# A change to a kernel

A Trainium2 kernel in raw Bass. Each change is traced through the code before it is run; then its result is given, and at the end why.

## The inputs

From the reference program:

~~~python
kernel_name = 'mk_conv_attn_hybrid_d2_conv_nchw128_8ac8be'
~~~

The reference program's inputs, by name, type and shape:

~~~text
x: float32 [4, 128, 64, 64]
L0_conv_mask: float32 [4, 1, 256, 256]
L1_attn_W_qkv: float32 [128, 384]
L1_attn_b_qkv: float32 [384]
L1_attn_W_proj: float32 [128, 128]
L1_attn_b_proj: float32 [128]
L1_ffn_gate_w: float32 [64, 128]
L1_ffn_gate_b: float32 [64]
L1_ffn_weight1: float32 [64, 129, 512]
L1_ffn_weight2: float32 [64, 513, 128]
~~~

## The kernel

This version passes the check below. Parts that the changes do not touch are left out, as marked.

~~~python
import concourse.bass as bass
from concourse import mybir
from contextlib import ExitStack
f32 = mybir.dt.float32
f32r = mybir.dt.float32r
ALU = mybir.AluOpType
ACT = mybir.ActivationFunctionType
AX = mybir.AxisListType
P = 128
NIMG = 4
IMG = 64
TOK = IMG * IMG
NT = TOK // P
BANK = 512
NC = TOK // BANK
H = 4
D = 32
G = 4
LOW = 32
LOC = LOW * LOW
PAD = LOW + 2
LT = LOC // P
ROWS = P // LOW
E = 64
HID = 512
HC = HID // P
GN_EPS, LN_EPS, PATCH_EPS = 1e-5, 1e-5, 1e-4
SCALE0 = 10.0
SCALE1 = float(P) ** -0.5
# ... lines 30 to 36 stand in the diff
NEG = E // EG
WBUFS = 4
LANES = P // EG
def slot_of(u):
    return 1 if u == 2 * NT - 1 else u % 3
def split_rows(ap):
    return ap.rearrange("p (q t) c -> p q t c", t=LT)
def tile_order(ap):
    return ap.rearrange("p (t q c) -> p q t c", q=ROWS, c=LOW)
def build(nc, x, mask, w_qkv, b_qkv, w_proj, b_proj, gate_w, gate_b, w1, w2, out):
    ctx = ExitStack()
    sems = {}
    def sem(name):
        if name not in sems:
            sems[name] = ctx.enter_context(nc.semaphore(name))
        return sems[name]
# ... lines 53 to 55 left out
    with ctx:
        def sb(name, shape, dt=f32):
            return ctx.enter_context(nc.sbuf_tensor(name, shape, dt))
        for n in ("load", "consts", "chain_pool", "chain_dve", "chain_act", "tr", "ready_a", "ready_b", "ready_c",
                  "ready_d", "ready_e", "ready_f", "ready_g", "ready_h", "store", "mm_a", "mm_b", "mm_c", "mm_d",
                  "free_a", "free_b", "free_c", "free_d", "exp_done", "scores_done", "pv_done", "sum_dve", "sum_pool",
                  "move", "misc_pe", "misc_free", "ln_tr", "ln_raw", "ln_var", "ln_log", "ln_exp", "ln_norm",
                  "ln_back", "ln_out"):
            sem(n)
        t_d = nc.dram_tensor("t_scratch", [NIMG, P, TOK], f32, kind="Internal").ap()
        sel_d = nc.dram_tensor("sel_scratch", [NIMG, E, TOK], f32, kind="Internal").ap()
        ps = ctx.enter_context(nc.psum_tensor("ps", [P, 8, BANK], f32))
        ident = sb("ident", [P, P])
# ... lines 69 to 74 left out
        wgT = sb("wgT", [P, E])
# ... lines 76 to 78 left out
        bg = sb("bg", [E, 1])
# ... lines 80 to 83 left out
        poolT = sb("poolT", [P, E, NIMG])
        bounded = sb("bounded", [1, 1], mybir.dt.int32)
        X = sb("X", [P, TOK])
        def newton_rsqrt(dve, chain, y, w, t):
            chain(nc.vector.tensor_tensor(t, y, y, ALU.mult))
            chain(nc.vector.tensor_tensor(t, t, w, ALU.mult))
            chain(nc.vector.tensor_scalar(t, t, -0.5, 1.5, ALU.mult, ALU.add))
            chain(nc.vector.tensor_tensor(y, y, t, ALU.mult))
# ... lines 92 to 98 left out
        with ExitStack() as tmp:
            wqkv = tmp.enter_context(nc.sbuf_tensor("wqkv", [P, 3 * P], f32))
            bqkv = tmp.enter_context(nc.sbuf_tensor("bqkv", [P, 3 * P], f32))
            gw = tmp.enter_context(nc.sbuf_tensor("gw", [E, P], f32))
# ... lines 103 to 105 left out
            with nc.Block() as block:
                @block.sync
                def _(sp):
                    sp.dma_start(wqkv[:], w_qkv).then_inc(sem("load"), 16)
                    sp.dma_start(bqkv[:], b_qkv.rearrange("(a n) -> a n", a=1).broadcast_to([P, 3 * P])).then_inc(sem("load"), 16)
                    sp.dma_start(gw[:], gate_w).then_inc(sem("load"), 16)
                    sp.dma_start(wp[:], w_proj).then_inc(sem("load"), 16)
                    b3 = b_qkv.rearrange("(p k) -> p k", k=3)
                    with nc.allow_non_contiguous_dma("128 bias values, once"):
                        sp.dma_start(bq[:], b3[:, 0:1]).then_inc(sem("load"), 16)
                        sp.dma_start(bk[:], b3[:, 1:2]).then_inc(sem("load"), 16)
                        sp.dma_start(bp[:], b_proj.rearrange("(p k) -> p k", k=1)).then_inc(sem("load"), 16)
                        sp.dma_start(bg[:], gate_b.rearrange("(p k) -> p k", k=1)).then_inc(sem("load"), 16)
                    sp.dma_start(mrow[:], mask[0:1, 0, :, :].rearrange("a (r s) c -> a r s c", s=8)[:, :, 0, :]).then_inc(sem("load"), 16)
                @block.gpsimd
                def _(pool):
                    chain = chain_of(pool, sem("chain_pool"))
                    chain(nc.gpsimd.memset(ident[:], 0.0))
                    chain(nc.gpsimd.affine_select(out=ident[:], in_=ident[:], compare_op=ALU.not_equal, fill=1.0,
# ... lines 125 to 137 left out
                def _(pe):
# ... lines 139 to 141 left out
                    nc.tensor.transpose(ps[:, 0, 0:E], gw[:], ident[0:E, 0:E]).then_inc(sem("tr"), 1)
# ... lines 143 to 147 left out
                def _(dve):
# ... lines 149 to 158 left out
                    nc.vector.tensor_copy(wgT[:], ps[:, 0, 0:E]).then_inc(sem("ready_a"), 1)
# ... lines 160 to 169 left out
        def ln_tensor(pe):
            for g in range(NC):
                if g >= 4:
                    pe.wait_ge(sem("ln_raw"), g - 3)
                for r in range(4):
                    j = 4 * g + r
                    last = nc.tensor.transpose(ps[:, g % 4, r * P:(r + 1) * P], X[:, j * P:(j + 1) * P], ident[:])
                last.then_inc(sem("ln_tr"), 1)
            return
        def ln_tensor_back(pe, tok):
            for g in range(NC):
# ... lines 181 to 183 left out
                for r in range(4):
                    last = nc.tensor.transpose(ps[:, 4 + g % 4, r * P:(r + 1) * P], tok[:, 4 * g + r, :], ident[:])
                last.then_inc(sem("ln_back"), 1)
        def ln_scalar(act, tok, wv_, yv_, xnT):
# ... lines 188 to 195 left out
            for g in range(NC):
                act.wait_ge(sem("ln_back"), g + 1)
                nc.scalar.activation(xnT[:, g * BANK:(g + 1) * BANK], ps[:, 4 + g % 4, :], ACT.Copy).then_inc(sem("ln_out"), 1)
        def ln_vector(dve, chain, tok, st, mv, w, y, t):
# ... lines 200 to 204 left out
            for j in range(NT):
# ... lines 206 to 211 left out
            for g in range(NC):
                for r in range(4):
                    j = 4 * g + r
                    last = nc.vector.tensor_scalar(tok[:, j, :], tok[:, j, :], mv[:, j, 0:1], y[:, j:j + 1],
                                                   ALU.subtract, ALU.mult)
                last.then_inc(sem("ln_norm"), 1)
        with nc.Fori(0, NIMG) as b:
            contextual_attention(nc, sem, chain_of, newton_rsqrt, b, x, X, ps, ident, ones, gmat, mm, left, right)
            clear_all()
            with ExitStack() as big:
                def sbb(name, shape, dt=f32):
                    return big.enter_context(nc.sbuf_tensor(name, shape, dt))
                xnT = sbb("xnT", [P, TOK + BANK])
                KS = sbb("KS", [3 * D, H, TOK], f32r)
                V = sbb("V", [P, NT, P])
                with ExitStack() as tmp:
                    def sbt(name, shape, dt=f32):
                        return tmp.enter_context(nc.sbuf_tensor(name, shape, dt))
                    tok = sbt("tok", [P, NT, P])
                    st = sbt("st", [P, NT, 6])
                    mv = sbt("mv", [P, NT, 2])
                    w = sbt("w", [P, NT])
                    y = sbt("y", [P, NT])
                    t = sbt("t", [P, NT])
                    khi = sbt("khi", [P, TOK], f32r)
                    klo = sbt("klo", [P, TOK], f32r)
                    with nc.Block() as block:
                        @block.gpsimd
                        def _(pool):
                            nc.gpsimd.memset(xnT[:, TOK:TOK + BANK], 0.0).then_inc(sem("consts"), 1)
                        @block.tensor
                        def _(pe):
                            ln_tensor(pe)
                            ln_tensor_back(pe, tok)
                            for g in range(NC):
                                pe.wait_ge(sem("ln_out"), g + 1)
                                if g >= 2:
                                    pe.wait_ge(sem("free_a"), g - 1)
                                    pe.wait_ge(sem("free_b"), g - 1)
                                nc.tensor.matmul(ps[:, g % 2, :], wk[:], xnT[:, g * BANK:(g + 1) * BANK],
# ... lines 252 to 258 left out
                        def _(act):
                            ln_scalar(act, tok, w[:], y[:], xnT)
                            for g in range(NC):
                                act.wait_ge(sem("mm_a"), g + 1)
                                nc.scalar.activation(khi[:, g * BANK:(g + 1) * BANK], ps[:, g % 2, :], ACT.Identity, bias=bk[:]).then_inc(sem("ready_a"), 1)
                        @block.vector
                        def _(dve):
                            chain = chain_of(dve, sem("chain_dve"))
                            ln_vector(dve, chain, tok, st, mv, w, y, t)
                            for g in range(NC):
                                dve.wait_ge(sem("ready_a"), g + 1)
                                nc.vector.scalar_tensor_tensor(klo[:, g * BANK:(g + 1) * BANK], ps[:, g % 2, :], bk[:], khi[:, g * BANK:(g + 1) * BANK].bitcast(f32),
                                                               ALU.add, ALU.subtract).then_inc(sem("free_a"), 1)
                                dve.wait_ge(sem("mm_b"), g + 1)
                                nc.vector.tensor_tensor(V[:, 4 * g:4 * g + 4, :], ps[:, 2 + g % 2, :].rearrange("p (r n) -> p r n", n=P),
                                                        bv[:].rearrange("p (o n) -> p o n", o=1).broadcast_to([P, 4, P]),
                                                        ALU.add).then_inc(sem("free_b"), 1)
                        @block.sync
                        def _(sp):
                            for k in range(2):
                                half = slice(k * (TOK // 2), (k + 1) * (TOK // 2))
                                sp.wait_ge(sem("free_a"), (k + 1) * NC // 2)
                                move_parts(sp, sem("move"), KS[:, :, half], khi[:, half], klo[:, half], (0, 0, 1))
                            sp.wait_ge(sem("move"), 16 * MOVES * 2)
# ... lines 283 to 287 left out
                with nc.Else():
                    self_attention_with_maximum(nc, sem, clear_all, X, ps, ident, wq, bq, wk, bk, wp, bp, xnT, V)
                    clear_all()
            with ExitStack() as tmp:
                def sbt(name, shape, dt=f32):
                    return tmp.enter_context(nc.sbuf_tensor(name, shape, dt))
                tok = sbt("tok2", [P, NT, P])
                xnT = sbt("xnT2", [P, TOK])
                st = sbt("st2", [P, NT, 6])
                mv = sbt("mv2", [P, NT, 2])
                w = sbt("w2s", [P, NT])
                y = sbt("y2", [P, NT])
                t = sbt("t2", [P, NT])
                logit = sbt("logit", [E, TOK])
                prob = sbt("prob", [E, TOK])
                rest = sbt("rest", [E, TOK])
                top = sbt("top", [E, 8])
                nmax = sbt("nmax", [E, 1])
                zsum = sbt("zsum", [E, 1])
                rz = sbt("rzg", [E, 1])
                selT = sbt("selT", [P, NT, E])
                with nc.Block() as block:
                    @block.sync
                    def _(sp):
                        sp.dma_start(t_d[bass.ds(b, 1)].rearrange("a p n -> (a p) n"), X[:]).then_inc(sem("store"), 16)
                        sp.wait_ge(sem("ready_d"), 1)
                        sp.dma_start(sel_d[bass.ds(b, 1)].rearrange("a p n -> (a p) n"), rest[:]).then_inc(sem("store"), 16)
                        sp.wait_ge(sem("store"), 32)
                    @block.tensor
                    def _(pe):
# ... lines 318 to 323 left out
                        pe.wait_ge(sem("ready_d"), 1)
# ... lines 325 to 334 left out
                    def _(act):
                        ln_scalar(act, tok, w[:], y[:], xnT)
                        for g in range(NC):
                            act.wait_ge(sem("mm_a"), g + 1)
                            nc.scalar.activation(logit[:, g * BANK:(g + 1) * BANK], ps[0:E, g, :], ACT.Identity, bias=bg[:]).then_inc(sem("ready_a"), 1)
                        act.wait_ge(sem("ready_b"), 1)
                        nc.scalar.activation(prob[:], logit[:], ACT.Exp, bias=nmax[:], accum_out=zsum[:]).then_inc(sem("ready_c"), 1)
                        for k in range(4):
                            act.wait_ge(sem("mm_b"), k + 1)
                            nc.scalar.activation(selT[:, 8 * k:8 * k + 8, :], ps[:, k, :].rearrange("p (r n) -> p r n", n=E), ACT.Copy).then_inc(sem("ready_e"), 1)
                    @block.vector
                    def _(dve):
# ... lines 347 to 350 left out
                        nc.vector.tensor_scalar(nmax[:], nmax[:], -1.0, None, ALU.mult).then_inc(sem("ready_b"), 1)
# ... lines 352 to 356 left out
                        nc.vector.tensor_tensor(rest[:], prob[:], rest[:], ALU.subtract).then_inc(sem("ready_d"), 1)
                        dve.wait_ge(sem("mm_c"), 1)
                        nc.vector.tensor_copy(poolT[:, :, bass.ds(b, 1)], ps[:, 4, 0:E].rearrange("p (e o) -> p e o", o=1)).then_inc(sem("ready_f"), 1)
            clear_all()
        experts(nc, sem, ps, ident, poolT, X, t_d, sel_d, w1, w2, out)
def move_parts(sp, moved, stack, high, low, parts):
    for k, part in enumerate(parts):
        for h in range(H):
            src = (high, low)[part][h * D:(h + 1) * D, :].bitcast(f32)
            sp.dma_start(stack[k * D:(k + 1) * D, h, :].bitcast(f32), src).then_inc(moved, 16)
def contextual_attention(nc, sem, chain_of, newton_rsqrt, b, x, X, ps, ident, ones, gmat, mm, left, right):
    with ExitStack() as tmp:
        def sbt(name, shape, dt=f32):
            return tmp.enter_context(nc.sbuf_tensor(name, shape, dt))
# ... lines 371 to 382 left out
        rz = sbt("rz0", [P, LT])
# ... lines 384 to 397 left out
        with nc.Block() as block:
            @block.sync
            def _(sp):
                sp.dma_start(X[:], x[bass.ds(b, 1)].rearrange("a c h w -> (a c) (h w)")).then_inc(sem("load"), 16)
# ... lines 402 to 420 left out
            def _(dve):
# ... lines 422 to 428 left out
                nc.vector.scalar_tensor_tensor(ge2[:, 1:2], gmv[:, 0:1], gmv[:, 0:1], gmv[:, 1:2], ALU.mult, ALU.add).then_inc(sem("ready_a"), 1)
# ... lines 430 to 435 left out
                nc.vector.tensor_copy(t, v).then_inc(sem("ready_b"), 1)
# ... lines 437 to 441 left out
                nc.vector.tensor_tensor(sq[:, 1:1 + LOW, 1:1 + LOW], down, down, ALU.mult).then_inc(sem("ready_d"), 1)
# ... lines 443 to 461 left out
                def finish(pt):
                    dve.wait_ge(sem("exp_done"), pt + 1)
                    chain(nc.vector.reciprocal(rz[:, pt:pt + 1], zs[:, pt:pt + 1]))
                    if pt >= 2:
                        dve.wait_ge(sem("mm_d"), pt - 1)
                    nc.vector.tensor_scalar(diag[pt % 2][:], ident[:], rz[:, pt:pt + 1], None, ALU.mult)
                    nc.vector.tensor_tensor(e[pt % 2][:], e[pt % 2][:], mm[:], ALU.mult).then_inc(sem("free_b"), 1)
                def fold_columns(pt):
# ... lines 470 to 472 left out
                    for i, lanes in enumerate(([max(j - 1, 0) for j in range(LOW)], [min(j + 1, LOW - 1) for j in range(LOW)])):
# ... lines 474 to 476 left out
                        nc.vector.scalar_tensor_tensor(C[i][:, :, 1 + ROWS * pt:1 + ROWS * pt + ROWS, :], sh[:, :, :, 2 * i:2 * i + LOW],
                                                       keep[:], s[:, :, :, 1:1 + LOW], ALU.mult, ALU.add).then_inc(sem("free_d"), 1)
                for pt in range(LT):
# ... lines 480 to 485 left out
                    nc.vector.tensor_scalar(nmx[:, pt:pt + 1], nmx[:, pt:pt + 1], -1.0, None, ALU.mult).then_inc(sem("free_a"), 1)
# ... lines 487 to 493 left out
                dve.wait_ge(sem("misc_pe"), 1)
                for t in range(LT - 1, -1, -1):
                    for i in range(2):
                        if t < LT - 1:
                            dve.wait_ge(sem("sum_dve"), 2 * (LT - 1 - t) + i - 1)
                        above = C[i][:, t - 1, 0:PAD - 1, :] if t else nextq[i][:]
                        nc.vector.tensor_tensor(C[i][:, t, 1:PAD, :], C[i][:, t, 1:PAD, :], above, ALU.add).then_inc(sem("sum_dve"), 1)
                dve.wait_ge(sem("pv_done"), 1)
                for a in range(2):
                    for i in range(2):
                        for n in range(2):
                            half = xv[:, a + LOW * n:LOW * n + LOW:2, i:IMG:2]
                            nc.vector.scalar_tensor_tensor(half, ps[:, 4 * a + 2 * i + n, :].rearrange("p (r c) -> p r c", c=LOW), 0.25, half,
                                                           ALU.mult, ALU.add).then_inc(sem("ready_a"), 1)
            @block.tensor
            def _(pe):
                pe.wait_ge(sem("ready_a"), 1)
                nc.tensor.matmul(ps[:, 7, 0:2], gmat[:], ge2[:], start=True, stop=True).then_inc(sem("mm_a"), 1)
                pe.wait_ge(sem("ready_d"), 1)
# ... lines 513 to 517 left out
                def scores(pt):
                    if pt >= 2:
                        pe.wait_ge(sem("free_a"), pt - 1)
# ... lines 521 to 544 left out
                for n in range(NX):
# ... lines 546 to 548 left out
                    last = nc.tensor.transpose(ps[:, 4 + n // 4 % 4, (n % 4) * P:(n % 4 + 1) * P], xs[:, a, i, t * P:(t + 1) * P], ident[:])
# ... lines 550 to 558 left out
                pe.wait_ge(sem("free_a"), LT)
# ... lines 560 to 563 left out
                last.then_inc(sem("misc_pe"), 1)
                for t in range(LT - 1, -1, -1):
                    for i in range(2):
                        pe.wait_ge(sem("sum_dve"), 2 * (LT - 1 - t) + i + 1)
# ... lines 568 to 571 left out
                last.then_inc(sem("pv_done"), 1)
            @block.scalar
            def _(act):
                act.wait_ge(sem("ready_b"), 1)
# ... lines 576 to 579 left out
                for k, part in enumerate((low_hi, low_lo)):
                    for v in range(3):
                        nc.scalar.activation(shifted[k][v][:], part[:, :, v:v + LOW].bitcast(f32), ACT.Copy).then_inc(sem("ln_norm"), 1)
                for a in range(2):
                    tiles = LT + a
                    for i in range(2):
                        dst = xs[:, a, i, 0:tiles * P].rearrange("p (t q c) -> p t q c", q=ROWS, c=LOW)
                        for q in range(ROWS):
                            r0 = 2 * LT * q + 1 - a
                            ins = nc.scalar.activation(dst[:, :, q, :], xg[:, r0:r0 + 2 * tiles - 1:2, i:IMG:2], ACT.Copy)
# ... lines 590 to 603 left out
                for pt in range(LT + 1):
                    if pt < LT:
                        act.wait_ge(sem("free_a"), pt + 1)
# ... lines 607 to 621 left out
def bound_logits(nc, sem, chain_of, ps, ones, wq, wk, bq, bk, bounded):
    with ExitStack() as tmp:
        def sbt(name, shape, dt=f32):
            return tmp.enter_context(nc.sbuf_tensor(name, shape, dt))
# ... lines 626 to 635 left out
        with nc.Block() as block:
            @block.gpsimd
            def _(pool):
# ... lines 639 to 641 left out
                chain(nc.gpsimd.affine_select(out=s3, in_=s3, compare_op=ALU.is_ge, fill=0.0, base=0,
                                              pattern=[[-D, H], [0, D]], channel_multiplier=1))
                chain(nc.gpsimd.affine_select(out=s3, in_=s3, compare_op=ALU.is_ge, fill=0.0, base=D - 1,
                                              pattern=[[D, H], [0, D]], channel_multiplier=-1))
            @block.tensor
            def _(pe):
# ... lines 648 to 652 left out
                pe.wait_ge(sem("ready_b"), 4)
# ... lines 654 to 657 left out
            def _(act):
# ... lines 659 to 661 left out
                nc.scalar.activation(roots[:, 0:2], roots[:, 0:2], ACT.Exp, scale=0.125).then_inc(sem("ready_d"), 1)
                nc.scalar.activation(roots[:, 2:4], roots[:, 2:4], ACT.Exp, scale=0.5).then_inc(sem("ready_d"), 1)
            @block.vector
            def _(dve):
                chain = chain_of(dve, sem("chain_dve"))
                dve.wait_ge(sem("chain_pool"), 3)
                for k in range(2):
                    dve.wait_ge(sem("mm_a"), k + 1)
                    nc.vector.tensor_tensor(gram[:, k, :], ps[:, k, 0:P], same[:], ALU.mult).then_inc(sem("ready_a"), 1)
                for k, bias in enumerate((bq, bk)):
                    nc.vector.tensor_tensor(rows[:, 2 + k:3 + k], bias[:], bias[:], ALU.mult).then_inc(sem("ready_b"), 1)
                for k in range(2):
                    dve.wait_ge(sem("mm_b"), k + 1)
                    chain(nc.vector.tensor_copy(square[:, k, :], ps[:, 2 + k, 0:P]))
                    nc.vector.tensor_tensor_reduce(out=scratch[:, k, :], in0=square[:, k, :], in1=square[:, k, :], scale=1.0, scalar=0.0,
                                                   op0=ALU.mult, op1=ALU.add, accum_out=rows[:, k:k + 1]).then_inc(sem("ready_b"), 1)
# ... lines 678 to 680 left out
                dve.wait_ge(sem("ready_d"), 2)
                chain(nc.vector.scalar_tensor_tensor(length[:], roots[:, 0:2], float(P) ** 0.5, roots[:, 2:4], ALU.mult, ALU.add))
                chain(nc.vector.tensor_tensor(fine[:, 4:5], length[:, 0:1], length[:, 1:2], ALU.mult))
# ... lines 684 to 688 left out
def self_attention_with_maximum(nc, sem, clear_all, X, ps, ident, wq, bq, wk, bk, wp, bp, xnT, V):
    with ExitStack() as tmp:
        def sbt(name, shape, dt=f32):
            return tmp.enter_context(nc.sbuf_tensor(name, shape, dt))
# ... lines 693 to 696 left out
        pt = sbt("pt", [P, NT, P])
        nmax = sbt("nmaxg", [P, H])
        total = sbt("total", [P, H])
        rtotal = sbt("rtotal", [P, H])
        heads = sbt("heads", [P, P])
        headsT = sbt("headsT", [P, P])
        with nc.Block() as block:
            @block.tensor
            def _(pe):
                for g in range(2 * NC):
                    if g >= 8:
                        pe.wait_ge(sem("free_a"), g // 2 - 3)
                        pe.wait_ge(sem("free_b"), g // 2 - 3)
                    nc.tensor.matmul(ps[:, g % 8, :], (wk, wq)[g % 2][:], xnT[:, g // 2 * BANK:(g // 2 + 1) * BANK],
                                     start=True, stop=True).then_inc(sem("mm_a"), 1)
            @block.scalar
            def _(act):
                for g in range(NC):
                    act.wait_ge(sem("mm_a"), 2 * g + 1)
                    nc.scalar.activation(kf[:, g * BANK:(g + 1) * BANK], ps[:, 2 * g % 8, :], ACT.Identity, bias=bk[:]).then_inc(sem("free_a"), 1)
            @block.vector
            def _(dve):
                for g in range(NC):
                    dve.wait_ge(sem("mm_a"), 2 * g + 2)
                    nc.vector.tensor_scalar(qf[:, g * BANK:(g + 1) * BANK], ps[:, (2 * g + 1) % 8, :], bq[:], None, ALU.add).then_inc(sem("free_b"), 1)
        clear_all()
        with nc.Fori(0, NT) as t:
            with nc.Block() as block:
                @block.tensor
                def _(pe):
                    pe.wait_ge(sem("ready_a"), 1)
                    for h in range(H):
                        rows = slice(h * D, (h + 1) * D)
                        if h:
                            pe.wait_ge(sem("ready_f"), h)
                        for g in range(NC):
                            nc.tensor.matmul(ps[:, g, :], qt[rows, :], kf[rows, g * BANK:(g + 1) * BANK],
                                             start=True, stop=True).then_inc(sem("mm_a"), 1)
                        pe.wait_ge(sem("ready_d"), h + 1)
                        for g in range(NC):
                            for r in range(4):
                                k = 4 * g + r
                                last = nc.tensor.transpose(ps[:, g, r * P:(r + 1) * P], row[:, k * P:(k + 1) * P], ident[:])
                            last.then_inc(sem("mm_b"), 1)
                        pe.wait_ge(sem("ready_e"), NC * (h + 1))
                        for k in range(NT):
                            last = nc.tensor.matmul(ps[:, 0, 0:D], pt[:, k, :], V[:, k, rows], start=(k == 0), stop=(k == NT - 1))
                        last.then_inc(sem("mm_c"), 1)
                    pe.wait_ge(sem("ready_f"), H)
                    nc.tensor.transpose(ps[:, 1, 0:P], heads[:], ident[:]).then_inc(sem("mm_d"), 1)
# ... lines 747 to 749 left out
                def _(act):
                    for h in range(H):
                        if h:
                            act.wait_ge(sem("mm_b"), NC * h)
                        for g in range(NC):
                            act.wait_ge(sem("mm_a"), NC * h + g + 1)
                            nc.scalar.activation(row[:, g * BANK:(g + 1) * BANK], ps[:, g, :], ACT.Copy).then_inc(sem("ready_b"), 1)
                        act.wait_ge(sem("ready_c"), h + 1)
                        nc.scalar.activation(row[:], row[:], ACT.Exp, bias=nmax[:, h:h + 1], scale=SCALE1, accum_out=total[:, h:h + 1]).then_inc(sem("ready_d"), 1)
# ... lines 759 to 761 left out
                def _(dve):
                    nc.vector.tensor_copy(qt[:], qf[:, bass.ds(t * P, P)]).then_inc(sem("ready_a"), 1)
                    for h in range(H):
                        dve.wait_ge(sem("ready_b"), NC * (h + 1))
                        nc.vector.reduce_max(nmax[:, h:h + 1], row[:], AX.X).then_inc(sem("chain_dve"), 1)
                        dve.wait_ge(sem("chain_dve"), 2 * h + 1)
                        nc.vector.tensor_scalar(nmax[:, h:h + 1], nmax[:, h:h + 1], -SCALE1, None, ALU.mult).then_inc(sem("ready_c"), 1)
                        dve.wait_ge(sem("ready_d"), h + 1)
                        nc.vector.reciprocal(rtotal[:, h:h + 1], total[:, h:h + 1]).then_inc(sem("chain_dve"), 1)
# ... lines 771 to 775 left out
                        nc.vector.tensor_scalar(heads[:, h * D:(h + 1) * D], ps[:, 0, 0:D], rtotal[:, h:h + 1], None, ALU.mult).then_inc(sem("ready_f"), 1)
                    dve.wait_ge(sem("mm_d"), 2)
                    xc = X[:, bass.ds(t * P, P)]
                    nc.vector.scalar_tensor_tensor(xc, ps[:, 2, 0:P], bp[:], xc, ALU.add, ALU.add).then_inc(sem("ready_h"), 1)
            clear_all()
def self_attention(nc, sem, X, ps, ones, wq, bq, wp, bp, xnT, KS, V):
    with ExitStack() as tmp:
        def sbt(name, shape, dt=f32):
            return tmp.enter_context(nc.sbuf_tensor(name, shape, dt))
        QS = sbt("QS", [3 * D, 2, H, BANK], f32r)
# ... lines 786 to 792 stand in the diff
        ND, NP_ = len(DVE_TILES) - 1, len(POOL_TILES) - 1
        def sums_with(tiles, kt):
            return max(tiles.index(kt), 1)
        with nc.Block() as block:
            @block.sync
            def _(sp):
                def stack(c, par):
                    sp.wait_ge(sem("ready_a"), c + 1)
                    move_parts(sp, sem("move"), QS[:, par, :, :], qhi[:], qlo[:], (0, 1, 0))
                stack(0, 0)
                stack(1, 1)
                with sp.Fori(1, NC - 1, 2) as i:
# ... lines 805 to 807 left out
                sp.wait_ge(sem("move"), 16 * MOVES * (NC + 1))
            @block.tensor
            def _(pe):
                def queries(c):
                    nc.tensor.matmul(ps[:, 7, :], wq[:], xnT[:, bass.ds(c * BANK, BANK)], start=True, stop=True).then_inc(sem("misc_pe"), 1)
                def scores(u, par):
                    kt, hp = u // 2, u % 2
                    for h in (2 * hp, 2 * hp + 1):
# ... lines 816 to 829 stand in the diff
                    nc.tensor.matmul(ps[:, 7, :], wp[:], rz[:], start=True, stop=True).then_inc(sem("misc_pe"), 1)
                def block_of(i, par, first):
                    nxt = 1 - par
                    for kt in range(NT):
                        for u in (2 * kt + 2, 2 * kt + 3):
                            if u < U:
                                if u >= 3:
                                    pe.wait_ge(sem("exp_done"), i * U + (U - 2 if u == U - 1 else u - 2))
                                scores(u, par)
                            elif u == U:
                                pe.wait_ge(sem("move"), (i + 2) * (16 * MOVES))
                                scores(0, nxt)
                            else:
                                pe.wait_ge(sem("exp_done"), (i + 1) * U)
                                scores(1, nxt)
                        if kt == 0 and not first:
                            pe.wait_ge(sem("free_a"), i)
                        pe.wait_ge(sem("exp_done"), i * U + (2 * kt + 2))
                        for h in range(H):
# ... lines 849 to 859 stand in the diff
                                pe.wait_ge(sem("misc_free"), i)
                            queries(i + 1)
                queries(0)
                pe.wait_ge(sem("move"), 16 * MOVES)
                scores(0, 0)
                scores(1, 0)
                block_of(0, 0, True)
                with pe.Fori(1, NC - 1, 2) as i:
# ... lines 868 to 874 stand in the diff
                def block_of(i, first):
                    for kt in range(NT):
                        if kt >= PBUFS:
                            k = kt - PBUFS
                            act.wait_ge(sem("pv_done"), i * NT + (k + 1))
                            if k in DVE_TILES:
                                act.wait_ge(sem("sum_dve"), i * ND + sums_with(DVE_TILES, k))
# ... lines 882 to 889 stand in the diff
                            s = 2 * slot_of(u)
                            nc.scalar.activation(PR[:, kt % PBUFS, hp * PAIR:(hp + 1) * PAIR], ps[:, s:s + 2, :].rearrange("p a n -> p (a n)"),
                                                 ACT.Exp, scale=SCALE1).then_inc(sem("exp_done"), 1)
                block_of(0, True)
                with act.Fori(1, NC) as i:
# ... lines 895 to 902 stand in the diff
                        if k == 1:
                            if not first:
                                pool.wait_ge(sem("misc_pe"), 3 * i)
                            nc.gpsimd.tensor_tensor(dst, PR[:, POOL_TILES[0] % PBUFS, :], PR[:, kt % PBUFS, :], ALU.add).then_inc(sem("sum_pool"), 1)
# ... lines 907 to 961 stand in the diff
        def sbt(name, shape, dt=f32):
# ... lines 963 to 995 stand in the diff
            def _(pool):
                for g in range(NEG):
                    if g >= WBUFS:
                        pool.wait_ge(sem("second_done"), g - WBUFS + 1)
                    es = slice(g * EG, (g + 1) * EG)
                    pool.dma_start(W2[:, g % WBUFS], w2[es, 0:HID, :].rearrange("e (p c) o -> p e c o", c=HC)).then_inc(w2_in[g % WBUFS], 16)
            @block.tensor
            def _(pe):
                def first(g):
# ... lines 1005 to 1007 left out
                    nc.tensor.matmul(ps[:, g % 2, :], pick[:, g * EG:(g + 1) * EG, :].rearrange("p e l -> p (e l)"), B1[:],
                                     start=True, stop=False)
                    for j in range(EG):
                        last = nc.tensor.matmul(ps[j * LANES:(j + 1) * LANES, g % 2, :], pooled[:, g * EG + j, :],
                                                W1[:, g % WBUFS, j, :], start=False, stop=True)
                    last.then_inc(sem("first_done"), 1)
                def turn(g):
# ... lines 1015 to 1017 left out
                    for c in range(HC):
                        last = nc.tensor.transpose(ps[:, 2 + g % 2, c * P:(c + 1) * P],
                                                   hid[:, g % 2, :].rearrange("p (m c) -> p m c", c=HC)[:, :, c], ident[:])
                    last.then_inc(sem("turned"), 1)
                def second(g):
# ... lines 1023 to 1026 left out
                    nc.tensor.matmul(ps[:, 4 + g % 2, 0:P], pick[:, g * EG:(g + 1) * EG, :].rearrange("p e l -> p (e l)"), B2[:],
                                     start=True, stop=False)
                    for j in range(EG):
                        for c in range(HC):
                            last = nc.tensor.matmul(ps[j * LANES:(j + 1) * LANES, 4 + g % 2, 0:P],
                                                    hidT[:, g % 2, c, j * LANES:(j + 1) * LANES],
                                                    W2[:, g % WBUFS, j, c, :], start=False, stop=(c == HC - 1))
                    last.then_inc(sem("second_done"), 1)
                def turn_result(g):
# ... lines 1036 to 1038 left out
                    nc.tensor.transpose(ps[:, 6 + g % 2, 0:P], res[:, g % 2, :], ident[:]).then_inc(sem("result_turned"), 1)
                pe.wait_ge(sem("bias_in"), 32)
                pe.wait_ge(sem("lanes_ready"), 2)
                for g in range(NEG + 3):
                    if g < NEG:
                        first(g)
                    if 1 <= g <= NEG:
                        turn(g - 1)
                    if 2 <= g <= NEG + 1:
                        second(g - 2)
                    if g >= 3:
                        turn_result(g - 3)
                pe.wait_ge(sem("result_kept"), NEG)
                for a in range(NIMG // 2):
                    last = nc.tensor.transpose(ps[:, 0, a * P:(a + 1) * P], outT[:, 2 * a:2 * a + 2, :].rearrange("p b e -> p (b e)"), ident[:])
# ... lines 1054 to 1066 stand in the diff
                for g in range(NEG):
                    act.wait_ge(sem("first_done"), g + 1)
                    if g >= 2:
                        act.wait_ge(sem("turned"), g - 1)
                    nc.scalar.activation(hid[:, g % 2, :], ps[:, g % 2, :], ACT.Gelu).then_inc(sem("gelu_done"), 1)
                for b in range(NIMG):
                    act.wait_ge(sem("added"), (b + 1) * NC)
                    act.dma_start(out[b].rearrange("c h w -> c (h w)"), images[b]).then_inc(sem("out_stored"), 16)
# ... lines 1075 to 1083 stand in the diff
                        dve.wait_ge(sem("turned"), g + 1)
                        if g >= 2:
                            dve.wait_ge(sem("second_done"), g - 1)
                        nc.vector.tensor_copy(hidT[:, g % 2], ps[:, 2 + g % 2, :].rearrange("p (c n) -> p c n", n=P)).then_inc(sem("turned_out"), 1)
                    if 1 <= g <= NEG:
                        dve.wait_ge(sem("second_done"), g)
                        if g >= 3:
                            dve.wait_ge(sem("result_turned"), g - 2)
                        nc.vector.tensor_copy(res[:, (g - 1) % 2, :], ps[:, 4 + (g - 1) % 2, 0:P]).then_inc(sem("result_out"), 1)
                    if g >= 2:
                        k = g - 2
                        dve.wait_ge(sem("result_turned"), k + 1)
# ... lines 1096 to 1103 stand in the diff
                        nc.vector.tensor_tensor(tc, ps[:, 4 + (b * NC + c) % 4, :], tc, ALU.add).then_inc(sem("added"), 1)
_INS = ['x', 'L0_conv_mask', 'L1_attn_W_qkv', 'L1_attn_b_qkv', 'L1_attn_W_proj', 'L1_attn_b_proj', 'L1_ffn_gate_w',
        'L1_ffn_gate_b', 'L1_ffn_weight1', 'L1_ffn_weight2']
_OUTS = [((4, 128, 64, 64), 'float32')]
def kernel(**inputs):
    import numpy as _np
    import concourse.bacc as _bacc
# ... lines 1111 to 1125 left out
~~~

## The check

Each version is built for the chip and then run in the instruction-level simulator with its race detector on. The run must end, and the outputs must be finite and agree with the reference within bounds. A version can fail by a data race, a semaphore race, a deadlock, NaN or inf, wrong values, a read of memory that it has not written, or a refusal by the build. The simulator fills memory that was never written with NaN and refuses most reads of bytes that still belong to an earlier tile.

## Change 1, to the kernel above

~~~diff
--- before.py
+++ after.py
@@ -30,7 +30,7 @@
 MOVES = 3 * H
 PBUFS = 4
 PAIR = 2 * BANK
-POOL_TILES = (2, 3, 6, 9, 12, 15, 18, 21, 24, 27)
+POOL_TILES = (2, 3, 6, 9, 12, 15, 18, 21, 24, 27, 30)
 DVE_TILES = tuple(t for t in range(NT) if t not in POOL_TILES)
 LOGIT_BOUND = 64.0
 EG = 4
@@ -786,7 +786,7 @@
         qhi = sbt("qhi", [P, BANK], f32r)
         qlo = sbt("qlo", [P, BANK], f32r)
         PR = sbt("PR", [P, PBUFS, H * BANK])
-        acc = sbt("acc", [P, 2, H * BANK])
+        acc = sbt("acc", [P, 3, H * BANK])
         raw = sbt("raw", [P, BANK])
         rz = sbt("rz", [P, BANK])
         U = 2 * NT
@@ -816,14 +816,14 @@
                         last = nc.tensor.matmul(ps[:, 2 * slot_of(u) + h % 2, :], KS[:, h, kt * P:(kt + 1) * P],
                                                 QS[:, par, h, :], start=True, stop=True)
                     last.then_inc(sem("scores_done"), 1)
-                def finish(c):
+                def finish(c, par):
                     pe.wait_ge(sem("ready_a"), c + 2)
                     pe.wait_ge(sem("sum_dve"), (c + 1) * ND)
                     pe.wait_ge(sem("sum_pool"), (c + 1) * NP_)
                     for h in range(H):
-                        for k in range(2):
+                        for k in (par, 2):
                             last = nc.tensor.matmul(ps[h * D:(h + 1) * D, 7, :], ones[:, 0:D],
-                                                    acc[:, k, h * BANK:(h + 1) * BANK], start=(k == 0), stop=(k == 1))
+                                                    acc[:, k, h * BANK:(h + 1) * BANK], start=(k < 2), stop=(k == 2))
                     last.then_inc(sem("misc_pe"), 1)
                 def project(c):
                     pe.wait_ge(sem("ready_b"), c + 1)
@@ -849,11 +849,11 @@
                             last = nc.tensor.matmul(ps[h * D:(h + 1) * D, 6, :], V[:, kt, h * D:(h + 1) * D],
                                                     PR[:, kt % PBUFS, h * BANK:(h + 1) * BANK], start=(kt == 0), stop=(kt == NT - 1))
                         last.then_inc(sem("pv_done"), 1)
-                        if kt == 1 and not first:
-                            finish(i - 1)
-                        if kt == 7 and not first:
+                        if kt == 2 and not first:
+                            finish(i - 1, nxt)
+                        if kt == 15 and not first:
                             project(i - 1)
-                        if kt == 13:
+                        if kt == 19:
                             if first:
                                 pe.wait_ge(sem("ready_a"), 1)
                             else:
@@ -868,7 +868,7 @@
                     block_of(i, 1, False)
                     block_of(i + 1, 0, False)
                 block_of(NC - 1, 1, False)
-                finish(NC - 1)
+                finish(NC - 1, 1)
                 project(NC - 1)
             @block.scalar
             def _(act):
@@ -882,8 +882,12 @@
                             else:
                                 act.wait_ge(sem("sum_pool"), i * NP_ + sums_with(POOL_TILES, k))
                         elif not first:
-                            act.wait_ge(sem("pv_done"), i * NT - (PBUFS - 1 - kt))
-                            act.wait_ge(sem("sum_dve"), i * ND - (PBUFS - 1 - kt))
+                            k = NT - PBUFS + kt
+                            act.wait_ge(sem("pv_done"), i * NT - (NT - 1 - k))
+                            if k in DVE_TILES:
+                                act.wait_ge(sem("sum_dve"), i * ND - (ND - sums_with(DVE_TILES, k)))
+                            else:
+                                act.wait_ge(sem("sum_pool"), i * NP_ - (NP_ - sums_with(POOL_TILES, k)))
                         for hp in range(2):
                             u = 2 * kt + hp
                             act.wait_ge(sem("scores_done"), i * U + (u + 1))
@@ -895,8 +899,12 @@
                     block_of(i, False)
             @block.gpsimd
             def _(pool):
+                def divide(i):
+                    pool.wait_ge(sem("free_a"), i)
+                    pool.wait_ge(sem("ready_d"), 2 * i)
+                    nc.gpsimd.tensor_tensor(rz[:], rz[:], raw[:], ALU.mult).then_inc(sem("ready_b"), 1)
                 def block_of(i, first):
-                    dst = acc[:, 1, :]
+                    dst = acc[:, 2, :]
                     for k, kt in enumerate(POOL_TILES):
                         if k >= 1:
                             pool.wait_ge(sem("exp_done"), i * U + (2 * kt + 2))
@@ -907,55 +915,61 @@
                         elif k > 1:
                             pool.wait_ge(sem("sum_pool"), i * NP_ + (k - 1))
                             nc.gpsimd.tensor_tensor(dst, dst, PR[:, kt % PBUFS, :], ALU.add).then_inc(sem("sum_pool"), 1)
+                        if kt == 9 and not first:
+                            divide(i)
                 block_of(0, True)
                 with pool.Fori(1, NC) as i:
                     block_of(i, False)
+                divide(NC)
             @block.vector
             def _(dve):
                 def queries_low(c):
                     dve.wait_ge(sem("ready_c"), c + 1)
                     nc.vector.scalar_tensor_tensor(qlo[:], ps[:, 7, :], bq[:], qhi[:].bitcast(f32), ALU.add, ALU.subtract).then_inc(sem("ready_a"), 1)
-                def finish(i):
+                def invert(i, part):
                     dve.wait_ge(sem("misc_pe"), 3 * i)
-                    nc.vector.reciprocal(rz[:], ps[:, 7, :]).then_inc(sem("ready_d"), 1)
-                    dve.wait_ge(sem("ready_d"), i)
-                    nc.vector.tensor_tensor(rz[:], rz[:], raw[:], ALU.mult).then_inc(sem("ready_b"), 1)
+                    half = slice(part * (BANK // 2), (part + 1) * (BANK // 2))
+                    nc.vector.reciprocal(rz[:, half], ps[:, 7, half]).then_inc(sem("ready_d"), 1)
                 def add_out(i):
                     dve.wait_ge(sem("misc_pe"), 3 * i + 1)
                     xc = X[:, bass.ds(i * BANK - BANK, BANK)]
                     nc.vector.scalar_tensor_tensor(xc, ps[:, 7, :], bp[:], xc, ALU.add, ALU.add).then_inc(sem("misc_free"), 1)
-                def block_of(i, first):
-                    dst = acc[:, 0, :]
+                def block_of(i, par, first):
+                    dst = acc[:, par, :]
                     for kt in range(NT):
                         k = DVE_TILES.index(kt) if kt in DVE_TILES else 0
+                        if kt == NT - 1:
+                            dve.wait_ge(sem("pv_done"), (i + 1) * NT)
+                            nc.vector.tensor_copy(raw[:], ps[:, 6, :]).then_inc(sem("free_a"), 1)
                         if k >= 1:
                             dve.wait_ge(sem("exp_done"), i * U + (2 * kt + 2))
                         if k == 1:
-                            if not first:
-                                dve.wait_ge(sem("misc_pe"), 3 * i)
                             nc.vector.tensor_tensor(dst, PR[:, DVE_TILES[0] % PBUFS, :], PR[:, kt % PBUFS, :], ALU.add).then_inc(sem("sum_dve"), 1)
                         elif k > 1:
                             dve.wait_ge(sem("sum_dve"), i * ND + (k - 1))
                             nc.vector.tensor_tensor(dst, dst, PR[:, kt % PBUFS, :], ALU.add).then_inc(sem("sum_dve"), 1)
-                        if kt == 4 and not first:
-                            finish(i)
+                        if kt == 5 and not first:
+                            invert(i, 0)
                         if kt == 8 and not first:
+                            invert(i, 1)
+                        if kt == 17 and not first:
                             add_out(i)
-                        if kt == 15:
+                        if kt == 21:
                             dve.wait_ge(sem("misc_pe"), 3 * i + 2)
                             dve.wait_ge(sem("move"), (i + 1) * (16 * MOVES))
                             nc.vector.tensor_scalar(qhi[:], ps[:, 7, :], bq[:], None, ALU.add).then_inc(sem("ready_c"), 1)
-                        if kt == 16:
+                        if kt == 23:
                             queries_low(i + 1)
-                    dve.wait_ge(sem("pv_done"), (i + 1) * NT)
-                    nc.vector.tensor_copy(raw[:], ps[:, 6, :]).then_inc(sem("free_a"), 1)
                 dve.wait_ge(sem("misc_pe"), 1)
                 nc.vector.tensor_scalar(qhi[:], ps[:, 7, :], bq[:], None, ALU.add).then_inc(sem("ready_c"), 1)
                 queries_low(0)
-                block_of(0, True)
-                with dve.Fori(1, NC) as i:
-                    block_of(i, False)
-                finish(NC)
+                block_of(0, 0, True)
+                with dve.Fori(1, NC - 1, 2) as i:
+                    block_of(i, 1, False)
+                    block_of(i + 1, 0, False)
+                block_of(NC - 1, 1, False)
+                invert(NC, 0)
+                invert(NC, 1)
                 add_out(NC)
 def experts(nc, sem, ps, ident, poolT, X, t_d, sel_d, w1, w2, out):
     with ExitStack() as tmp:
@@ -963,33 +977,36 @@
             return tmp.enter_context(nc.sbuf_tensor(name, shape, dt))
         W1 = sbt("W1", [P, WBUFS, EG, HID])
         W2 = sbt("W2", [P, WBUFS, EG, HC, P])
-        B1 = sbt("B1", [E, HID])
-        B2 = sbt("B2", [E, P])
-        pick = sbt("pick", [E, E, LANES])
+        B1 = sbt("B1", [P, HID])
+        B2 = sbt("B2", [P, P])
+        pick = sbt("pick", [P, E, LANES])
         pooled = sbt("pooled", [P, E, LANES])
         hid = sbt("hid", [P, 2, HID])
         hidT = sbt("hidT", [P, 2, HC, P])
         res = sbt("res", [P, 2, P])
         outT = sbt("outT", [P, NIMG, E])
-        outE = sbt("outE", [P, NIMG // 2, P])
+        outE = sbt("outE", [P, NIMG, P])
         tin = sbt("tin", [P, NIMG - 1, TOK])
         sin = sbt("sin", [P, NIMG // 2, TOK])
         w1_in = [sem(f"w1_in{k}") for k in range(WBUFS)]
         w2_in = [sem(f"w2_in{k}") for k in range(WBUFS)]
-        tok_in = [sem(f"tok_in{b}") for b in range(NIMG)]
+        tok_in = [sem(f"tok_in{b}") for b in range(NIMG - 1)]
+        sel_in = [sem(f"sel_in{a}") for a in range(NIMG // 2)]
         images = [tin[:, b] for b in range(NIMG - 1)] + [X[:]]
         with nc.Block() as block:
             @block.sync
             def _(sp):
-                sp.dma_start(B1[:], w1[:, P, :]).then_inc(sem("bias_in"), 16)
-                sp.dma_start(B2[:], w2[:, HID, :]).then_inc(sem("bias_in"), 16)
+                sp.wait_ge(sem("zeroed"), 1)
+                sp.dma_start(B1[0:E], w1[:, P, :]).then_inc(sem("bias_in"), 16)
+                sp.dma_start(B2[0:E], w2[:, HID, :]).then_inc(sem("bias_in"), 16)
                 for g in range(NEG):
                     if g >= WBUFS:
                         sp.wait_ge(sem("first_done"), g - WBUFS + 1)
                     es = slice(g * EG, (g + 1) * EG)
                     sp.dma_start(W1[:, g % WBUFS], w1[es, 0:P, :].rearrange("e d h -> d e h")).then_inc(w1_in[g % WBUFS], 16)
                 for b in range(NIMG):
-                    sp.dma_start(sin[E * (b % 2):E * (b % 2) + E, b // 2], sel_d[b]).then_inc(tok_in[b], 16)
+                    if b % 2 == 0:
+                        sp.dma_start(sin[:, b // 2], sel_d[b:b + 2].rearrange("b e n -> (b e) n")).then_inc(sel_in[b // 2], 16)
                     if b < NIMG - 1:
                         sp.dma_start(tin[:, b], t_d[b]).then_inc(tok_in[b], 16)
             @block.gpsimd
@@ -1054,13 +1071,12 @@
                 last.then_inc(sem("outputs_turned"), 1)
                 pe.wait_ge(sem("outputs_ready"), 1)
                 for b in range(NIMG):
-                    half = slice(E * (b % 2), E * (b % 2) + E)
-                    pe.wait_ge(tok_in[b], 32 if b < NIMG - 1 else 16)
+                    pe.wait_ge(sel_in[b // 2], 16)
                     for c in range(NC):
                         n = b * NC + c
                         if n >= 4:
                             pe.wait_ge(sem("added"), n - 3)
-                        nc.tensor.matmul(ps[:, 4 + n % 4, :], outE[half, b // 2, :], sin[half, b // 2, c * BANK:(c + 1) * BANK],
+                        nc.tensor.matmul(ps[:, 4 + n % 4, :], outE[:, b, :], sin[:, b // 2, c * BANK:(c + 1) * BANK],
                                          start=True, stop=True).then_inc(sem("spread"), 1)
             @block.scalar
             def _(act):
@@ -1075,9 +1091,12 @@
                 act.wait_ge(sem("out_stored"), 16 * NIMG)
             @block.vector
             def _(dve):
-                nc.vector.memset(pooled[:], 0.0).then_inc(sem("pooled_zero"), 1)
-                nc.vector.tensor_copy(pick[:], ident[0:E, 0:E].rearrange("p (e o) -> p e o", o=1).broadcast_to([E, E, LANES])).then_inc(sem("lanes_ready"), 1)
-                dve.wait_ge(sem("pooled_zero"), 1)
+                nc.vector.memset(B1[:], 0.0)
+                nc.vector.memset(B2[:], 0.0)
+                nc.vector.memset(outE[:], 0.0)
+                nc.vector.memset(pooled[:], 0.0).then_inc(sem("zeroed"), 1)
+                nc.vector.tensor_copy(pick[:], ident[:, 0:E].rearrange("p (e o) -> p e o", o=1).broadcast_to([P, E, LANES])).then_inc(sem("lanes_ready"), 1)
+                dve.wait_ge(sem("zeroed"), 1)
                 nc.vector.tensor_copy(pooled[:, :, 0:NIMG], poolT[:]).then_inc(sem("lanes_ready"), 1)
                 for g in range(NEG + 2):
                     if g < NEG:
@@ -1096,8 +1115,13 @@
                         nc.vector.tensor_copy(outT[:, :, k * EG:(k + 1) * EG].rearrange("p b e -> p e b"),
                                               ps[:, 6 + k % 2, 0:P].rearrange("p (e l) -> p e l", l=LANES)[:, :, 0:NIMG]).then_inc(sem("result_kept"), 1)
                 dve.wait_ge(sem("outputs_turned"), 1)
-                nc.vector.tensor_copy(outE[:], ps[:, 0, 0:NIMG // 2 * P].rearrange("e (b n) -> e b n", n=P)).then_inc(sem("outputs_ready"), 1)
                 for b in range(NIMG):
+                    half = slice(E * (b % 2), E * (b % 2) + E)
+                    last = nc.vector.tensor_copy(outE[half, b, :], ps[half, 0, b // 2 * P:(b // 2 + 1) * P])
+                last.then_inc(sem("outputs_ready"), 1)
+                for b in range(NIMG):
+                    if b < NIMG - 1:
+                        dve.wait_ge(tok_in[b], 16)
                     for c in range(NC):
                         dve.wait_ge(sem("spread"), b * NC + c + 1)
                         tc = images[b][:, c * BANK:(c + 1) * BANK]
~~~

### Trace

1. The hunks in order.
- Constants: tile 30 joins `POOL_TILES`.
- `acc` grows from 2 to 3 planes of 8192 bytes.
- PE `finish(c, par)` sums `acc[par]` and `acc[2]` into bank 7. It moves to kt 2, `project` to 15 and `queries` to 19.
- ACT: waits for tiles 0 to 3 are split by owner.
- Pool: `dst = acc[:, 2, :]`, plus a new `divide` (rz, raw, free_a, ready_d, ready_b).
- DVE: `invert` in halves, the raw copy inside kt 31, alternate planes, a two-block Fori.
- Experts: B1, B2 and pick on 128 partitions, outE with one plane per image, `zeroed`, `sel_in`, and `tok_in` waited on by DVE.

2. Counts. DVE_TILES = 0,1,4,5,7,8,10,11,13,14,16,17,19,20,22,23,25,26,28,29,31, which is 21 tiles, so ND = 20. The pool list has 11, so NP_ = 10. Each engine's sums per block are k = 1..20 and k = 1..10, which match.

3. Space in attention. X 16384, xnT 18432, KS 65536, V 16384, QS 16384, qhi+qlo 4096, PR 32768, acc 24576, raw+rz 4096: 198656 bytes. The limit is about 208 KiB, leaving about 14,200. Printed persistents are ident 512, wgT 256 and poolT 1024, plus small ones. Thirteen declaration lines are left out. If they are the names used later (ones, gmat, mm, left, right, wq, wk, wv, wp, bv, bq, bk, bp) with mm at 4096 and seven others at 512, the persistents come to about 9.7 KB, so about 208400 bytes in total. That fits by roughly 4.5 KB, though the exact sum rests on unseen lines. In experts, LANES partition slices imply EG = 4: 178688 + X 16384 + 9.7 KB is about 204800, which fits.

4. ACT, block i, tile 0: k = 28. pv_done for tile 28 of the previous block is i*32-3, and `NT - 1 - k` = 3. Index 18 gives sum_dve i*20-2, which is the sum reading tile 28. Tile 1: k = 29, i*20-1. Tile 2: k = 30, pool index 10, sum_pool i*10, the last pool sum. Tile 3: k = 31, sum_dve i*20. Inside a block, tile 4 needs the first DVE sum and tile 6 the first pool sum. Every PR slot is released by its actual reader.

5. misc_pe: queries(0) gives 1 and block 0 gives 2. Block 1 gives 3 (finish), 4 (project), 5 (queries). So block i gives 3i, 3i+1, 3i+2, as the waits in `invert`, `add_out` and kt 21 expect. The tail has finish 24 and project 25, and `invert(NC, ..)` waits 24 and `add_out(NC)` 25.

6. Is acc[par] overwritten while PE reads it? DVE dropped its misc_pe wait at k == 1. Block 2 writes plane 0, last read by finish(0), which gives misc_pe 3. DVE already passed `dve.wait_ge(sem("misc_pe"), 3 * i)` with i = 1 in block 1. Block 7 writes plane 1, read by finish(5) at 18, and block 6's invert waited 18. Plane 2 keeps Pool's wait `pool.wait_ge(sem("misc_pe"), 3 * i)`. PE's parity: block 1 has par 1 and nxt 0, so it finishes block 0, plane 0. The tail `finish(NC - 1, 1)` matches block 7. start on k < 2 and stop on 2 open and close each quadrant once.

7. Does the raw copy at kt 31 deadlock? DVE waits pv_done (i+1)*32 before summing tile 31. PE's last PV needs exp_done of tile 31, whose slot was freed by tile 27 (Pool), and before it `move` (i+2)*192, fed by queries_low at DVE kt 23. Neither needs DVE's tile 31 sum. ACT's next tile 3 needs that sum, but PE's PV of tile 31 comes earlier. The next PV into bank 6 waits `free_a` i, so the copy is protected from an overwrite.

8. Middle trip, i = 3. PE at kt 2 runs finish(2): ready_a 4 (from kt 23 of block 2), sum_dve 60, sum_pool 30, all owed by finished tiles. Pool's tile 3 sum waits misc_pe 9, issued at PE kt 2 before any need for exp of tile 7. DVE at kt 5 inverts half 0 and at kt 8 half 1, so ready_d reaches 6. Pool after tile 9 waits free_a 3 and ready_d 6 = 2i. DVE reaches kt 8 with no pool tile beyond 3 required (exp 7 needs slot 3). Then ready_b 3, which PE's project at kt 15 waits for as c+1. DVE add_out at kt 17 waits 10; PE at 15 needs no DVE sum past tile 12 or so. PE queries at kt 19 waits misc_free 3, set after DVE kt 17, whose exp comes from scores issued at kt 16. DVE kt 21 waits 11, from PE kt 19, whose scores reach tile 20 and no further is required. The ring closes without a cycle.

9. Could rz or raw race across engines? Pool multiplies rz in place, PE reads after ready_b, and DVE writes rz again at invert(i+1), after add_out(i) saw project complete. Pool's read of raw precedes ready_b, then project, then add_out at kt 17, then DVE's copy at kt 31. Bank 7: project waits ready_b, which follows both halves' ready_d. For `rz` and `raw` the wait `misc_pe >= 3i+1` in `add_out` carries the order before DVE's next write. Pool touches only SBUF here, each operand on the same partitions, so its unsynchronised cores do not matter.

10. qhi and QS: the write at kt 21 waits move (i+1)*192. stack(i+1) cannot start before ready_a i+2. QS of the other parity was read last in block i-1, complete before misc_pe 3i+2. The sync loop body is left out but its counts are unchanged.

11. Experts: three memsets carry no increment and `zeroed` sits on the fourth. Is the DMA into B1[0:E] ordered after B1's memset? The Trainium skill's TensorE page gives VectorE a strict FIFO queue. The fourth memset, far longer than a write tail, completes after the earlier ones, and sync waits `zeroed`. The passing kernel's ln_norm likewise covers four writes with one increment. PE waits bias_in 32, so B1's upper half is zero and the lower half loaded.

12. pick copies ident[:, 0:E]; rows 64 to 127 are zero there. It gives a K = 128 stationary of 4*32 columns, rhs [128, 512], legal, and the upper rows add 0*0.

13. outE: for b = 1, half = 64:128 and columns 0:128 of bank 0. The transpose a = 0 put (b e) there, so partition 64+e is image 1. b = 3 takes columns 128:256. The other half stays zero from the memset. DVE waited `zeroed` before it, and in and out start at the same partition. sin[:, a] holds images 2a and 2a+1 as (b e), both finite, so zero times the other image adds nothing.

14. tok_in: each now has one load of 16, waited by DVE before `tc`; image 3 is X, with no semaphore. sel_in 16 guards each pair for PE. No reader of sin or tin is left without a wait. New names zeroed and sel_in are used once, after the loop.

15. Register expressions: DVE now uses i + 1 inside Fori, as PE's loop already does, and `bass.ds(i * BANK - BANK, BANK)` gives columns 512..1023 for i = 2, the block whose projection just finished.

16. Weighing: no fault found. The riskiest new access is Pool's in-place write of rz against DVE's and PE's, closed by ready_d 2i, ready_b and the misc_pe wait in `add_out`. The residual doubt is the unseen persistent space and the single `zeroed` increment. The forecast is that the version will pass.

Verdict before the run: it passes the check (chance of passing: 87 in 100).

### Result

The version passed the check.

## Why change 1 passed

A near version deadlocked:

~~~text
DeadlockException: Deadlock detected!
simulate(): machine quiescent with 14 timeline(s) still parked — deadlock:
  Core 0: ACT waits for PE, PE waits for PL, PL waits for ACT.
  The program has branches, so an instruction said to be still to come may never run.
  Core 0: ACT is stuck at I-4001 (Activation, kernel.py:895): scores_done (Sem124) is 96 and must be >= 97. PE I-1818 (Matmult, kernel.py:816) adds 1 on each pass of its loop, and PE is stuck in that loop at I-2424; 263 more instructions would add to it.
[cut]
~~~

From that version to this one:

~~~diff
--- before.py
+++ after.py
@@ -852,7 +852,7 @@
                         if kt == 2 and not first:
                             finish(i - 1, nxt)
-                        if kt == 14 and not first:
+                        if kt == 15 and not first:
                             project(i - 1)
-                        if kt == 18:
+                        if kt == 19:
                             if first:
                                 pe.wait_ge(sem("ready_a"), 1)
@@ -916,5 +916,5 @@
                             pool.wait_ge(sem("sum_pool"), i * NP_ + (k - 1))
                             nc.gpsimd.tensor_tensor(dst, dst, PR[:, kt % PBUFS, :], ALU.add).then_inc(sem("sum_pool"), 1)
-                        if kt == 10 and not first:
+                        if kt == 9 and not first:
                             divide(i)
                 block_of(0, True)
@@ -955,9 +955,9 @@
                         if kt == 17 and not first:
                             add_out(i)
-                        if kt == 20:
+                        if kt == 21:
                             dve.wait_ge(sem("misc_pe"), 3 * i + 2)
                             dve.wait_ge(sem("move"), (i + 1) * (16 * MOVES))
                             nc.vector.tensor_scalar(qhi[:], ps[:, 7, :], bq[:], None, ALU.add).then_inc(sem("ready_c"), 1)
-                        if kt == 22:
+                        if kt == 23:
                             queries_low(i + 1)
                 dve.wait_ge(sem("misc_pe"), 1)
~~~

The easiest place to break is the handover of `rz` from DVE through Pool to PE. `project(i - 1)` waits `pe.wait_ge(sem("ready_b"), c + 1)`, and inside the Fori only Pool's `divide(i)` raises `ready_b`. That call stands in a loop over `POOL_TILES`, so its guard must name a member. Here it is `if kt == 9 and not first:`, and 9 is one.

The near version tests `kt == 10`, a DVE tile. The guard is never true, so `divide` is left only after the loop. In block 1, PE at kt 14 has issued units 0 to 31, making scores_done 64 + 32 = 96, and then enters `project(0)`, which waits for ready_b 1. ACT needs 97 for tile 16, as the message prints. Pool has passed tile 15 and waits for the exp of tile 18. That is the printed ring ACT, PE, PL; that I-2424 is this `ready_b` wait is likely, since its semaphore is not shown.

With 9, Pool needs `free_a` i and `ready_d` 2i. DVE supplies the second at kt 8, which needs no pool sum beyond tile 3, so `ready_b` needs nothing that PE issues after `project` at kt 15. Moving `project` from 14 to 15 alone would leave the signal missing (not run). The rule, that a wait needs a reachable increment, comes from the code.

The trace in hindsight. The forecast was right. Step 8 decided it: it runs block 3, places `divide` after tile 9, and gets free_a 3, ready_d 6 and ready_b 3, all of which recount correctly. It takes tile 9's membership from the list in step 2 without naming the guard as the risk. Step 8's "past tile 12 or so" is loose: PE at kt 15 needs the exp of tile 15, hence the DVE sum of tile 11. Step 3 guessed the sizes on left-out lines; the accepted build settles that space. Step 11 rests on FIFO order for memsets sharing one increment; the simulator accepts it, but its completion order on the chip stays not run.

To carry over. When an action is hung on `kt == n` inside a loop over a sparse tile tuple, check that n is in the tuple, and that each wait on the semaphore it raises has an increment reachable before it.
